# A change to a kernel

A Trainium2 kernel in Tile. Each change is traced through the code before it is run; then its result is given, and at the end why.

## The inputs

The reference program's inputs, by name, type and shape:

~~~text
L0_attn_x: float32 [32, 256, 128]
L0_attn_norm_gamma: float32 [128]
L0_attn_norm_beta: float32 [128]
L0_attn_in_w: float32 [128, 768]
L0_attn_in_b: float32 [768]
L0_attn_conv_w: float32 [256, 1, 3]
L0_attn_conv_b: float32 [256]
L0_attn_A_log: float32 [256, 64]
L0_attn_B_p: float32 [256, 64]
L0_attn_C_p: float32 [256, 64]
L0_attn_D_p: float32 [256]
L0_attn_out_w: float32 [256, 128]
L0_attn_out_b: float32 [128]
L0_ffn_gate_w: float32 [16, 128]
L0_ffn_Wg: float32 [16, 256, 128]
L0_ffn_Wu: float32 [16, 256, 128]
L0_ffn_Wd: float32 [16, 128, 256]
L0_ffn_Ws_g: float32 [256, 128]
L0_ffn_Ws_u: float32 [256, 128]
L0_ffn_Ws_d: float32 [128, 256]
L1_attn_qkv_w: float32 [128, 384]
L1_attn_qkv_b: float32 [384]
L1_attn_gate_w: float32 [128, 128]
L1_attn_gate_b: float32 [128]
L1_attn_ln_g: float32 [128]
L1_attn_ln_b: float32 [128]
L1_ffn_gate_w: float32 [128, 8]
L1_ffn_gate_b: float32 [8]
L1_ffn_w1: float32 [8, 128, 512]
L1_ffn_b1: float32 [8, 512]
L1_ffn_w2: float32 [8, 512, 128]
L1_ffn_b2: float32 [8, 128]
L1_ffn_ws1: float32 [128, 512]
L1_ffn_bs1: float32 [512]
L1_ffn_ws2: float32 [512, 128]
L1_ffn_bs2: float32 [128]
L2_attn_W_dq: float32 [128, 32]
L2_attn_W_uq: float32 [32, 128]
L2_attn_W_dkv: float32 [128, 32]
L2_attn_W_uk: float32 [32, 128]
L2_attn_W_uv: float32 [32, 128]
L2_attn_W_o: float32 [128, 128]
L2_ffn_base_W: float32 [128, 128]
L2_ffn_base_b: float32 [128]
L2_ffn_shared_A: float32 [16, 128]
L2_ffn_shared_B: float32 [128, 16]
L2_ffn_routed_A: float32 [6, 16, 128]
L2_ffn_routed_B: float32 [6, 128, 16]
L2_ffn_router_W: float32 [6, 128]
L2_ffn_router_b: float32 [6]
L3_attn_W_in: float32 [128, 128]
L3_attn_b_in: float32 [128]
L3_attn_W_out: float32 [128, 128]
L3_attn_b_out: float32 [128]
L3_attn_decay: float32 []
L3_attn_mix: float32 []
L3_ffn_in_proj_w: float32 [384, 128]
L3_ffn_in_proj_b: float32 [384]
L3_ffn_out_proj_w: float32 [128, 128]
L3_ffn_out_proj_b: float32 [128]
L3_ffn_ln1_g: float32 [128]
L3_ffn_ln1_b: float32 [128]
L3_ffn_ln2_g: float32 [128]
L3_ffn_ln2_b: float32 [128]
L3_ffn_w_group: float32 [128, 4]
L3_ffn_b_group: float32 [4]
L3_ffn_w_expert: float32 [4, 128, 2]
L3_ffn_b_expert: float32 [4, 2]
L3_ffn_w1: float32 [8, 128, 256]
L3_ffn_b1: float32 [8, 256]
L3_ffn_w2: float32 [8, 256, 128]
L3_ffn_b2: float32 [8, 128]
~~~

## The kernel

This version passes the check below. Parts that the changes do not touch are left out, as marked.

~~~python
from contextlib import ExitStack
import numpy as np
import concourse.bass as bass
import concourse.tile as tile
from concourse import mybir
# ... lines 6 to 11 stand in the diff
PSUM = bass.MemoryType.PSUM
DRAM = bass.MemoryType.DRAM
P = 128
NB, SEQ, D = 32, 256, 128
NT = NB * SEQ // P
NBLK = NT // 4
LN_EPS = 1e-5
NEG = -1e30
class Ctx:
    def __init__(self, tc, ins, es):
        self.tc, self.nc, self.ins = tc, tc.nc, ins
        nc = self.nc
        self.cp = es.enter_context(tc.tile_pool(name="persist", bufs=1))
        cp = self.cp
        self.x = cp.tile([P, NT, D], F32, name="x_sb")
        self.ident = cp.tile([P, P], F32, name="ident")
        make_identity(nc, self.ident)
        self.ones = cp.tile([1, P], F32, name="ones_row")
        nc.gpsimd.memset(self.ones, 1.0)
    def pool(self, es, name, bufs=1, space=None):
        kw = {} if space is None else {"space": space}
        return es.enter_context(self.tc.tile_pool(name=name, bufs=bufs, **kw))
    def load(self, pool, name, src=None, shape=None, eng=None):
        src = self.ins[name] if src is None else src
        t = pool.tile(list(shape or src.shape), F32, name=f"w_{name}")
# ... lines 37 to 42 left out
    def rsqrt(self, pool, v, tag):
        nc = self.nc
        shape = list(v.shape)
        r = pool.tile(shape, F32, name=f"r_{tag}")
        t = pool.tile(shape, F32, name=f"t_{tag}")
# ... lines 48 to 51 left out
        nc.vector.tensor_scalar(t, t, -0.5, 1.5, ALU.mult, ALU.add)
        nc.vector.tensor_mul(r, r, t)
        return r
    def ln_stats(self, pool, src, tag, double=False):
        nc = self.nc
        st = pool.tile([P, NT, 6], F32, name=f"st_{tag}")
        for j in range(NT):
            nc.vector.bn_stats(st[:, j, :], src[:, j, :])
        mean = pool.tile([P, NT], F32, name=f"mean_{tag}")
        dif = pool.tile([P, NT], F32, name=f"dif_{tag}")
        m2 = pool.tile([P, NT], F32, name=f"m2_{tag}")
        nc.vector.tensor_add(mean, st[:, :, 1], st[:, :, 4])
        nc.vector.tensor_scalar_mul(mean, mean, 0.5)
        nc.vector.tensor_sub(dif, st[:, :, 1], st[:, :, 4])
        nc.vector.tensor_mul(dif, dif, dif)
        nc.vector.tensor_add(m2, st[:, :, 2], st[:, :, 5])
        nc.vector.scalar_tensor_tensor(m2, dif, D / 4.0, m2, ALU.mult, ALU.add)
        ve = pool.tile([P, NT], F32, name=f"ve_{tag}")
        nc.vector.tensor_scalar(ve, m2, 1.0 / D, LN_EPS, ALU.mult, ALU.add)
        r = self.rsqrt(pool, ve, tag)
        if not double:
            return mean, r
        v2 = pool.tile([P, NT], F32, name=f"v2_{tag}")
        nc.vector.tensor_mul(v2, r, r)
        nc.vector.tensor_mul(v2, v2, m2)
        nc.vector.tensor_scalar(v2, v2, 1.0 / D, LN_EPS, ALU.mult, ALU.add)
        r2 = self.rsqrt(pool, v2, tag + "d")
        nc.vector.tensor_mul(r2, r2, r)
        return mean, r, r2
    def normed(self, out, j, mean, r, src=None):
        src = self.x if src is None else src
        self.nc.vector.tensor_scalar(
            out, src[:, j, :], mean[:, j : j + 1], r[:, j : j + 1], ALU.subtract, ALU.mult
        )
    def transpose4(self, ps, xn):
        for i in range(4):
            self.nc.tensor.transpose(ps[:, i * P : (i + 1) * P], xn[:, i, :], self.ident)
    def block_rows(self, pool, name, n):
        nc = self.nc
        m = pool.tile([P, n], F32, name=name)
        nc.vector.tensor_reduce(
            m, self.ident.rearrange("p (n k) -> p n k", n=n), axis=AX.X, op=ALU.add
        )
        return m
    def softmax(self, pool, out, lg):
        nc = self.nc
        n, k = lg.shape[1:]
        m = pool.tile([P, n], F32, name=f"sm_{n}")
        nc.vector.tensor_reduce(m, lg, axis=AX.X, op=ALU.max)
        nc.vector.tensor_sub(out, lg, m.unsqueeze(2).to_broadcast([P, n, k]))
        nc.scalar.activation(out, out, AF.Exp)
        nc.vector.tensor_reduce(m, out, axis=AX.X, op=ALU.add)
        nc.vector.reciprocal(m, m)
        nc.vector.tensor_mul(out, out, m.unsqueeze(2).to_broadcast([P, n, k]))
    def causal(self, pool, name="tri"):
# ... lines 107 to 109 left out
        nc.gpsimd.affine_select(
            out=m, in_=m, pattern=[[1, P]], compare_op=ALU.is_ge, fill=0.0, base=0,
            channel_multiplier=-1,
        )
        return m
    def top(self, pool, v, count):
        nc = self.nc
        n, k = v.shape[1:]
        beat = pool.tile([P, n, k, k], F32, name=f"beat{k}")
        nc.gpsimd.memset(beat, 0.0)
        for e in range(k):
            for lo, hi, op in ((0, e, ALU.is_gt), (e + 1, k, ALU.is_ge)):
                if lo < hi:
                    nc.vector.tensor_tensor(
                        beat[:, :, lo:hi, e], v[:, :, e : e + 1].to_broadcast([P, n, hi - lo]),
                        v[:, :, lo:hi], op,
                    )
        m = pool.tile([P, n, k], F32, name=f"top{k}")
        nc.vector.tensor_reduce(m, beat, axis=AX.X, op=ALU.add)
        nc.vector.tensor_scalar(m, m, count - 0.5, None, ALU.is_lt)
        return m
    def to_channels(self, dst, pp, wk, stats, affine=None):
        nc = self.nc
        for blk in range(NBLK):
            xn = wk.tile([P, 4, D], F32, name="xn")
            for i in range(4):
                self.normed(xn[:, i, :], 4 * blk + i, *stats)
            t = pp.tile([P, 512], F32, name="t")
            self.transpose4(t, xn)
            if affine is None:
                nc.scalar.copy(dst[:, blk, :], t)
            else:
                nc.scalar.activation(
                    dst[:, blk, :], t, AF.Identity, bias=affine[1], scale=affine[0]
                )
def l0_attn(K):
    nc, ins = K.nc, K.ins
    DI, NS, KW = 256, 64, 384
    GC = 4
    with ExitStack() as es:
        sp = K.pool(es, "a0", 1)
        wk = K.pool(es, "a0w", 2)
# ... lines 152 to 155 left out
        cols = K.load(sp, "a0_cols")
# ... lines 157 to 162 left out
        mean, r, r2 = K.ln_stats(sp, K.x, "a0", double=True)
# ... lines 164 to 173 left out
        nc.gpsimd.iota(
            tt, pattern=[[-1, SEQ]], base=SEQ - 1, channel_multiplier=0,
# ... lines 176 to 191 left out
        exps = impulse(0)
        with ExitStack() as ks:
# ... lines 194 to 210 left out
            for row, t in ((0, 0), (2, SEQ - 1)):
                nc.gpsimd.affine_select(
                    out=valid, in_=valid, pattern=[[1, SEQ]], compare_op=ALU.not_equal, fill=0.0,
                    base=-row * SEQ - t, channel_multiplier=SEQ,
                )
        with ExitStack() as ps:
            ps.enter_context(K.tc.issue_after(exps))
            pt = K.pool(ps, "a0pt", 2, PSUM)
            pu = K.pool(ps, "a0pu", 3, PSUM)
            for blk in range(NBLK):
                xn = wk.tile([P, 4, D], F32, name="xn")
# ... lines 222 to 233 left out
                for b in (2 * blk, 2 * blk + 1):
                    up = pu.tile([P, 2, DI], F32, name="up")
# ... lines 236 to 250 left out
        with ExitStack() as ps:
            tp = K.pool(ps, "a0tp", 4)
            py = K.pool(ps, "a0py", 3, PSUM)
            for g in range(DI // 8):
# ... lines 255 to 270 left out
                dst = u[:, g * 8 : g * 8 + 8].rearrange("p c h b -> p (c h b)")
# ... lines 272 to 324 left out
def l0_ffn(K):
# ... lines 326 to 328 left out
    with ExitStack() as es:
        sp = K.pool(es, "f0", 1)
        xn = sp.tile([P, NT, D], F32, name="xn")
# ... lines 332 to 337 left out
        mean, r = K.ln_stats(sp, K.x, "f0")
# ... lines 339 to 355 left out
        nc.gpsimd.iota(
            tok, pattern=[[P, 2]], base=0, channel_multiplier=1,
# ... lines 358 to 360 left out
        nc.gpsimd.iota(
            pos, pattern=[[1, SEQ]], base=0, channel_multiplier=0,
            allow_small_or_imprecise_dtypes=True,
        )
        with ExitStack() as ts:
            xp = K.pool(ts, "f0x", 1)
            wk = K.pool(ts, "f0w", 2)
            xnT = xp.tile([P, NBLK, 512], F32, name="xnT")
            sc = xp.tile([P, 2, NB, NE], F32, name="sc")
            with ExitStack() as ps:
                pt = K.pool(ps, "f0pt", 2, PSUM)
# ... lines 372 to 387 left out
            pt = K.pool(ts, "f0pt2", 1, PSUM)
# ... lines 389 to 514 left out
        with ExitStack() as ps:
            bw = K.pool(ps, "f0b", 2)
            pt = K.pool(ps, "f0bt", 2, PSUM)
# ... lines 518 to 521 left out
                put = bw.tile([P, 4, SEQ], F32, name="put")
# ... lines 523 to 540 left out
def l1_attn(K):
    nc, ins = K.nc, K.ins
    with ExitStack() as es:
        sp = K.pool(es, "a1", 1)
        wk = K.pool(es, "a1w", 3)
        w = K.load(sp, "a1_w")
        wq, wkk, wv, wg = (w[:, i * D : (i + 1) * D] for i in range(4))
        bv = K.load(sp, "a1_bv")
        cols = K.load(sp, "a1_cols")
        bq, bk, bg, gamma, beta = (cols[:, i : i + 1] for i in range(5))
        mean, _, r2 = K.ln_stats(sp, K.x, "a1", double=True)
        xnT = sp.tile([P, NBLK, 512], F32, name="xnT")
# ... lines 553 to 561 left out
        with ExitStack() as ps:
            pp = K.pool(ps, "a1pt", 2, PSUM)
# ... lines 564 to 573 left out
        with ExitStack() as ps:
            pq = K.pool(ps, "a1pq", 2, PSUM)
            pv = K.pool(ps, "a1pv", 2, PSUM)
            pa = K.pool(ps, "a1pa", 2, PSUM)
            po = K.pool(ps, "a1po", 2, PSUM)
            for blk in range(NBLK):
                qp = pq.tile([P, 512], F32, name="qp")
# ... lines 581 to 584 left out
                kb = kg[:, blk, :]
# ... lines 586 to 602 left out
                for b in range(2):
                    c = b * SEQ
                    at = pa.tile([P, 3, P], F32, name="at")
                    nc.tensor.matmul(
                        at[:, 0:2, :], k[:, c : c + P], q[:, c : c + SEQ], start=True, stop=True
                    )
                    nc.tensor.matmul(
                        at[:, 2, :], k[:, c + P : c + SEQ], q[:, c + P : c + SEQ],
                        start=True, stop=True,
                    )
                    a = wk.tile([P, 3, P], F32, name="a")
                    nc.vector.tensor_mul(a, at, mask)
                    o = po.tile([P, 2, D + 1], F32, name="o")
                    for h, tiles in ((0, ((0, 0),)), (1, ((1, 0), (2, 1)))):
                        for n, (i, sh) in enumerate(tiles):
                            nc.tensor.matmul(
                                o[:, h, :], a[:, i, :], v[:, 2 * b + sh, :],
                                start=n == 0, stop=n == len(tiles) - 1,
                            )
                    den = wk.tile([P, 2], F32, name="den")
                    nc.vector.tensor_scalar_add(den, o[:, :, D], 1e-6)
                    nc.vector.reciprocal(den, den)
                    for h in range(2):
                        xj = K.x[:, 4 * blk + 2 * b + h, :]
                        nc.vector.scalar_tensor_tensor(
                            xj, o[:, h, 0:D], den[:, h : h + 1], xj, ALU.mult, ALU.add
                        )
def l1_ffn(K):
# ... lines 631 to 633 left out
    with ExitStack() as es:
        sp = K.pool(es, "f1", 1)
# ... lines 636 to 646 left out
        mean, r = K.ln_stats(sp, K.x, "f1")
        xnT = sp.tile([P, NBLK, 512], F32, name="xnT")
        cmb = sp.tile([P, NT, NE + 1], F32, name="cmb")
        cmbT = sp.tile([NE + 1, NBLK, 512], F32, name="cmbT")
        nc.gpsimd.memset(cmb, 1.0)
        with ExitStack() as ps:
            wk = K.pool(ps, "f1w", 3)
            cp = K.pool(ps, "f1c", 1)
            pp = K.pool(ps, "f1pt", 2, PSUM)
            pl = K.pool(ps, "f1pl", 1, PSUM)
            K.to_channels(xnT, pp, wk, (mean, r))
            lp = pl.tile([P, NT, NE], F32, name="lp")
            nc.tensor.matmul(
                lp, K.ones, gate_b.unsqueeze(1).to_broadcast([1, NT, NE]), start=True, stop=False
            )
            for j in range(NT):
                nc.tensor.matmul(
                    lp[:, j, :], xnT[:, j // 4, j % 4 * P : (j % 4 + 1) * P], gate_w,
                    start=False, stop=j == NT - 1,
                )
            lg = cp.tile([P, NT, NE], F32, name="lg")
            nc.scalar.copy(lg, lp)
            top = K.top(cp, lg, 2)
            m = cp.tile([P, NT], F32, name="m")
            nc.vector.tensor_reduce(m, lg, axis=AX.X, op=ALU.max)
            nc.vector.tensor_sub(lg, lg, m.unsqueeze(2).to_broadcast([P, NT, NE]))
            nc.scalar.activation(lg, lg, AF.Exp)
            nc.vector.tensor_mul(lg, lg, top)
            nc.vector.tensor_reduce(m, lg, axis=AX.X, op=ALU.add)
            nc.vector.reciprocal(m, m)
            nc.vector.tensor_mul(
                cmb[:, :, 0:NE], lg, m.unsqueeze(2).to_broadcast([P, NT, NE])
            )
            for blk in range(NBLK):
                t = pp.tile([NE + 1, 512], F32, name="ct")
                for i in range(4):
                    nc.tensor.transpose(t[:, i * P : (i + 1) * P], cmb[:, 4 * blk + i, :], K.ident)
                nc.scalar.copy(cmbT[:, blk, :], t)
# ... lines 685 to 687 left out
        for e in range(NE + 1):
# ... lines 689 to 691 left out
            for blk in range(NBLK):
                h = hw.tile([P, FC, 512], F32, name="h")
                for c in range(FC):
                    hp = ph.tile([P, 512], F32, name="hp")
                    nc.tensor.matmul(
                        hp, w1[:, c * P : (c + 1) * P], xnT[:, blk, :], start=True, stop=True
                    )
                    nc.scalar.activation(
                        h[:, c, :], hp, AF.Gelu, bias=b1[:, e * FC + c : e * FC + c + 1]
# ... lines 701 to 704 left out
                        nc.tensor.matmul(
                            o[:, i, :], h[:, c, i * P : (i + 1) * P], w2[:, c, :],
                            start=c == 0, stop=c == FC - 1 and e < NE,
                        )
                    if e == NE:
                        nc.tensor.matmul(
                            o[:, i, :], cmbT[:, blk, i * P : (i + 1) * P], b2,
                            start=False, stop=True,
                        )
                if e == NE:
                    xb = K.x[:, 4 * blk : 4 * blk + 4, :]
                    nc.vector.tensor_add(xb, xb, o)
                    continue
                for i in range(4):
                    j = 4 * blk + i
                    nc.vector.scalar_tensor_tensor(
                        K.x[:, j, :], o[:, i, :], cmb[:, j, e : e + 1], K.x[:, j, :],
# ... lines 722 to 845 stand in the diff
                nc.tensor.transpose(t[:, g, :], o[:, g, h * P : (h + 1) * P], K.ident)
            heads = t.rearrange("p g (i c) -> p (g i) c", c=32)
            rec = wp.tile([P, HEADS], F32, name="rec")
            on = wp.tile([P, HEADS, HD], F32, name="on")
            nc.vector.reciprocal(rec, heads[:, :, ONE])
# ... lines 851 to 861 stand in the diff
                t, K.ones, bo.unsqueeze(1).to_broadcast([1, 2, P]), start=True, stop=False
            )
        for h in range(2):
            nc.tensor.matmul(
                t[:, h, :], oT[:, h * P : (h + 1) * P], wo,
                start=bo is None, stop=bo is None or h == 1,
# ... lines 868 to 914 stand in the diff
    NR = R * (NE + 1)
    with ExitStack() as es:
        sp = K.pool(es, "f2", 1)
        wk = K.pool(es, "f2w", 3)
        base = K.load(sp, "f2_base")
        down = K.load(sp, "f2_down")
        up = K.load(sp, "f2_up")
        rw = K.load(sp, "f2_router_w")
        rb = K.load(sp, "f2_router_b")
        mean, r = K.ln_stats(sp, K.x, "f2")
        xnT = sp.tile([P, NBLK, 512], F32, name="xnT")
        gate = sp.tile([P, NT, NE], F32, name="gate")
        with ExitStack() as ps:
            pp = K.pool(ps, "f2pt", 2, PSUM)
            pl = K.pool(ps, "f2pl", 1, PSUM)
            K.to_channels(xnT, pp, wk, (mean, r))
            lg = pl.tile([P, NT, NE], F32, name="lg")
            nc.tensor.matmul(
                lg, K.ones, rb.unsqueeze(1).to_broadcast([1, NT, NE]), start=True, stop=False
            )
            for j in range(NT):
                nc.tensor.matmul(
                    lg[:, j, :], xnT[:, j // 4, j % 4 * P : (j % 4 + 1) * P], rw,
                    start=False, stop=j == NT - 1,
                )
            K.softmax(sp, gate, lg)
        top = K.top(sp, gate, 2)
        nc.vector.tensor_mul(gate, gate, top)
        den = sp.tile([P, NT], F32, name="den")
        nc.vector.tensor_reduce(den, gate, axis=AX.X, op=ALU.add)
        nc.vector.tensor_scalar_add(den, den, 1e-6)
        nc.vector.reciprocal(den, den)
        nc.vector.tensor_mul(gate, gate, den.unsqueeze(2).to_broadcast([P, NT, NE]))
# ... lines 948 to 950 left out
        with ExitStack() as ps:
            ph = K.pool(ps, "f2ph", 2, PSUM)
            pp = K.pool(ps, "f2pp", 2, PSUM)
            po = K.pool(ps, "f2po", 2, PSUM)
            for blk in range(NBLK):
                hp = ph.tile([P, 4, NR], F32, name="hp")
                for i in range(4):
                    nc.tensor.matmul(
                        hp[:, i, :], xnT[:, blk, i * P : (i + 1) * P], down, start=True, stop=True
                    )
                h = hs[blk % 2]
                nc.scalar.copy(h[:, :, 0:R], hp[:, :, 0:R])
                g = gate[:, 4 * blk : 4 * blk + 4, :].unsqueeze(3).to_broadcast([P, 4, NE, R])
                nc.vector.tensor_mul(
                    h[:, :, R:NR].rearrange("p i (e r) -> p i e r", r=R),
                    hp[:, :, R:NR].rearrange("p i (e r) -> p i e r", r=R), g,
                )
                t = pp.tile([NR + 1, 512], F32, name="t")
                for i in range(4):
                    nc.tensor.transpose(t[:, i * P : (i + 1) * P], h[:, i, :], K.ident)
                hT = wk.tile([NR + 1, 512], F32, name="hT")
                nc.scalar.copy(hT, t)
                o = po.tile([P, 4, D], F32, name="o")
                for i in range(4):
                    s = slice(i * P, (i + 1) * P)
                    nc.tensor.matmul(o[:, i, :], xnT[:, blk, s], base, start=True, stop=False)
                    nc.tensor.matmul(o[:, i, :], hT[:, s], up, start=False, stop=True)
                xb = K.x[:, 4 * blk : 4 * blk + 4, :]
                nc.vector.tensor_add(xb, xb, o)
def l3_attn(K):
    nc, ins = K.nc, K.ins
    with ExitStack() as es:
        sp = K.pool(es, "a3", 1)
        wk = K.pool(es, "a3w", 3)
# ... lines 985 to 989 left out
        mean, r = K.ln_stats(sp, K.x, "a3")
# ... lines 991 to 993 left out
        nc.vector.tensor_scalar(rest, dm[:, 1:2], -1.0, 1.0, ALU.mult, ALU.add)
        nc.vector.tensor_scalar(w_now, w_in, dm[:, 1:2], None, ALU.mult)
        nc.vector.tensor_scalar(w_old, w_in, rest, None, ALU.mult)
        decay = sp.tile([P, SEQ], F32, name="decay")
        nc.vector.tensor_copy(decay, dm[:, 0:1].to_broadcast([P, SEQ]))
        xnT = [sp.tile([P, 2, SEQ + 1], F32, name=f"xnT{i}") for i in range(3)]
        for t in xnT:
            nc.gpsimd.memset(t[:, :, 0:1], 0.0)
        pp = K.pool(es, "a3pt", 2, PSUM)
        ph = K.pool(es, "a3ph", 2, PSUM)
        po = K.pool(es, "a3po", 2, PSUM)
        for blk in range(NBLK):
            xn = wk.tile([P, 4, D], F32, name="xn")
            for i in range(4):
                K.normed(xn[:, i, :], 4 * blk + i, mean, r)
            t = pp.tile([P, 512], F32, name="t")
            K.transpose4(t, xn)
            xt = xnT[blk % 3]
            nc.scalar.copy(xt[:, :, 1 : SEQ + 1], t.rearrange("p (b s) -> p b s", b=2))
            hp = ph.tile([P, 512], F32, name="hp")
            nc.tensor.matmul(hp, w_now, xt[:, :, 1 : SEQ + 1], start=True, stop=False)
            nc.tensor.matmul(hp, w_old, xt[:, :, 0:SEQ], start=False, stop=True)
            h = wk.tile([P, 2, SEQ], F32, name="h")
            nc.scalar.activation(h.rearrange("p b s -> p (b s)"), hp, AF.Relu, bias=b_in)
            st = wk.tile([P, 2, SEQ], F32, name="st")
            for b in range(2):
                nc.vector.tensor_tensor_scan(
                    st[:, b, :], decay, h[:, b, :], 0.0, ALU.mult, ALU.add
                )
            o = po.tile([P, 4, D], F32, name="o")
            nc.tensor.matmul(
                o, K.ones, b_out.unsqueeze(1).to_broadcast([1, 4, D]), start=True, stop=False
            )
            for i in range(4):
                nc.tensor.matmul(
                    o[:, i, :], st[:, i // 2, i % 2 * P : (i % 2 + 1) * P], w_out,
                    start=False, stop=i == 3,
                )
            xb = K.x[:, 4 * blk : 4 * blk + 4, :]
            nc.vector.tensor_add(xb, xb, o)
def l3_ffn(K):
    nc, ins = K.nc, K.ins
    NG, NE, F = 4, 8, 256
    FC = F // P
# ... lines 1038 to 1047 stand in the diff
                K.transpose4(t, y[:, 4 * blk : 4 * blk + 4, :])
# ... lines 1049 to 1065 stand in the diff
                K.load(ew, "f3_w1", ins["f3_w1"][e]),
                K.load(ew, "f3_w2", ins["f3_w2"][e].rearrange("(c p) d -> p c d", p=P), [P, FC, D]),
            )
        nxt = expert(0)
        ln = K.load_bcast(sp, "f3_ln", 4 * D).rearrange("p (n d) -> p n d", n=4)
        gate_w = K.load(sp, "f3_gate_w")
        gate_b = K.load(sp, "f3_gate_b")
        b1 = K.load(sp, "f3_b1")
        b2 = K.load(sp, "f3_b2")
        def affine(t, i):
            n = t.shape[1]
            nc.gpsimd.tensor_mul(t, t, ln[:, i : i + 1, :].to_broadcast([P, n, D]))
            nc.gpsimd.tensor_add(t, t, ln[:, i + 1 : i + 2, :].to_broadcast([P, n, D]))
        cmb = sp.tile([P, NT, NE], F32, name="cmb")
        with ExitStack() as ps:
            gp = K.pool(ps, "f3g", 1)
            pp = K.pool(ps, "f3pg", 2, PSUM)
            pl = K.pool(ps, "f3pl", 1, PSUM)
            mean, r = K.ln_stats(gp, y, "f3a")
            for blk in range(NBLK):
                for j in range(4 * blk, 4 * blk + 4):
                    K.normed(y[:, j, :], j, mean, r, src=y)
                affine(y[:, 4 * blk : 4 * blk + 4, :], 0)
            channels(pp)
            n = NT // 2
            bank = pl.tile([P, 2, 512], F32, name="ge")
            ge = bank[:, :, 0 : n * (NG + NE)].rearrange("p h (n e) -> p h n e", n=n)
            for h in range(2):
                nc.tensor.matmul(
                    ge[:, h], K.ones, gate_b.unsqueeze(1).to_broadcast([1, n, NG + NE]),
                    start=True, stop=False,
                )
                for j in range(n):
                    t = h * n + j
                    nc.tensor.matmul(
                        ge[:, h, j, :], xnT[:, t // 4, t % 4 * P : (t % 4 + 1) * P], gate_w,
                        start=False, stop=j == n - 1,
                    )
            lg = gp.tile([P, NT, NG], F32, name="lg")
            le = gp.tile([P, NT, NE], F32, name="le")
            for h in range(2):
                nc.scalar.copy(lg[:, h * n : (h + 1) * n, :], ge[:, h, :, 0:NG])
                nc.scalar.copy(le[:, h * n : (h + 1) * n, :], ge[:, h, :, NG:])
# ... lines 1109 to 1111 left out
            nc.vector.tensor_mul(lg, lg, K.top(gp, lg, 1))
            nc.vector.tensor_mul(le2, le2, K.top(gp, le2, 1))
            nc.vector.tensor_mul(
                cmb.rearrange("p n (g e) -> p (n g) e", e=2), le2,
                lg.rearrange("p n g -> p (n g)").unsqueeze(2).to_broadcast([P, NT * NG, 2]),
# ... lines 1117 to 1119 left out
            for blk in range(NBLK):
                t = pp.tile([NE, 512], F32, name="ct")
                for i in range(4):
                    nc.tensor.transpose(t[:, i * P : (i + 1) * P], cmb[:, 4 * blk + i, :], K.ident)
                cT = cw.tile([NE, 512], F32, name="cT")
                nc.scalar.copy(cT, t)
# ... lines 1126 to 1132 left out
        with ExitStack() as ps:
# ... lines 1134 to 1136 left out
            for e in range(NE):
# ... lines 1138 to 1140 left out
                for blk in range(NBLK):
                    h = hw.tile([P, FC, 512], F32, name="h")
                    for c in range(FC):
                        hp = ph.tile([P, 512], F32, name="hp")
                        nc.tensor.matmul(
                            hp, w1[:, c * P : (c + 1) * P], xnT[:, blk, :], start=True, stop=True
                        )
                        nc.scalar.activation(
                            h[:, c, :], hp, AF.Relu, bias=b1[:, e * FC + c : e * FC + c + 1]
# ... lines 1150 to 1157 left out
                    for i in range(4):
                        j = 4 * blk + i
                        nc.vector.scalar_tensor_tensor(
                            y[:, j, :], o[:, i, :], cmb[:, j, e : e + 1], y[:, j, :],
                            ALU.mult, ALU.add,
                        )
        mean, r = K.ln_stats(sp, y, "f3b")
        for blk in range(NBLK):
            yb = y[:, 4 * blk : 4 * blk + 4, :]
            xb = K.x[:, 4 * blk : 4 * blk + 4, :]
            for j in range(4 * blk, 4 * blk + 4):
                K.normed(y[:, j, :], j, mean, r, src=y)
# ... lines 1170 to 1172 left out
def build(tc, ins, out, stages=None):
    with ExitStack() as es:
        K = Ctx(tc, ins, es)
# ... lines 1176 to 1181 left out
        for f in STAGES if stages is None else stages:
            f(K)
        dst = out.rearrange("(j p) d -> p j d", p=P)
        for i in range(8):
            (nc.sync if i % 2 == 0 else nc.scalar).dma_start(
                dst[:, i * 8 : i * 8 + 8, :], K.x[:, i * 8 : i * 8 + 8, :]
            )
def layout(i):
    def col(*vs):
        return np.ascontiguousarray(
            np.concatenate([np.asarray(v).reshape(-1, P).T for v in vs], axis=1)
        )
    def row(v):
        return np.asarray(v).reshape(1, -1)
    L = {"x": np.asarray(i["L0_attn_x"]).reshape(NB * SEQ, D)}
    a = {k[8:]: np.asarray(v) for k, v in i.items() if k.startswith("L0_attn_")}
    L["a0_in_w"] = a["in_w"]
    L["a0_in_bu"] = row(a["in_b"][:256])
    L["a0_cols"] = col(a["norm_gamma"], a["norm_beta"], a["in_b"][256:], a["D_p"])
    L["a0_conv_w"] = a["conv_w"][:, 0, :].T
    L["a0_conv_b"] = row(a["conv_b"])
    L["a0_A"], L["a0_B"], L["a0_C"] = a["A_log"], a["B_p"], a["C_p"]
    L["a0_out_w"], L["a0_out_b"] = a["out_w"], row(a["out_b"])
    a = {k[7:]: np.asarray(v) for k, v in i.items() if k.startswith("L0_ffn_")}
    L["f0_gate_w"] = a["gate_w"].T
    L["f0_wsg"], L["f0_wsu"], L["f0_wsd"] = a["Ws_g"].T, a["Ws_u"].T, a["Ws_d"].T
    for n in ("wg", "wu", "wd"):
        L["f0_" + n] = a[n.capitalize()].transpose(0, 2, 1)
    a = {k[8:]: np.asarray(v) for k, v in i.items() if k.startswith("L1_attn_")}
    L["a1_w"] = np.concatenate([a["qkv_w"], a["gate_w"]], axis=1)
    L["a1_cols"] = col(a["qkv_b"][:256], a["gate_b"], a["ln_g"], a["ln_b"])
    L["a1_bv"] = row(a["qkv_b"][256:])
    a = {k[7:]: np.asarray(v) for k, v in i.items() if k.startswith("L1_ffn_")}
    L["f1_gate_w"], L["f1_gate_b"] = a["gate_w"], row(a["gate_b"])
    L["f1_w1"] = np.concatenate([a["w1"], a["ws1"][None]])
# ... lines 1217 to 1230 stand in the diff
    L["f2_down"] = np.concatenate([a["shared_A"], a["routed_A"].reshape(-1, D)]).T
    L["f2_up"] = np.concatenate(
        [a["shared_B"].T, a["routed_B"].transpose(0, 2, 1).reshape(-1, D), row(a["base_b"])]
    )
    L["f2_router_w"], L["f2_router_b"] = a["router_W"].T, row(a["router_b"])
    a = {k[8:]: np.asarray(v) for k, v in i.items() if k.startswith("L3_attn_")}
    L["a3_w_in"], L["a3_w_out"] = a["W_in"].T, a["W_out"].T
    L["a3_b_in"], L["a3_b_out"] = col(a["b_in"]), row(a["b_out"])
    L["a3_dm"] = row(np.stack([a["decay"], a["mix"]]))
# ... lines 1240 to 1248 stand in the diff
        [a["w_group"], a["w_expert"].transpose(1, 0, 2).reshape(D, -1)], axis=1
    )
    L["f3_gate_b"] = row(np.concatenate([a["b_group"], a["b_expert"].reshape(-1)]))
    L["f3_w1"], L["f3_b1"] = a["w1"], col(a["b1"])
    L["f3_w2"], L["f3_b2"] = a["w2"], a["b2"]
    return {k: np.ascontiguousarray(v) for k, v in L.items()}
def kernel(**inputs):
    import concourse.bacc as bacc
    from concourse.bass_utils import run_bass_kernel_spmd
    nc = bacc.Bacc("TRN2", target_bir_lowering=False, num_devices=1)
    arrays = layout(inputs)
    ins = {
        n: nc.dram_tensor(f"in_{n}", a.shape, mybir.dt.from_np(a.dtype), kind="ExternalInput").ap()
        for n, a in arrays.items()
    }
    out = nc.dram_tensor("out_0", (NB * SEQ, D), F32, kind="ExternalOutput").ap()
    with tile.TileContext(nc) as tc:
        build(tc, ins, out)
    r = run_bass_kernel_spmd(nc, [{f"in_{n}": a for n, a in arrays.items()}], core_ids=[0])
    return r.results[0]["out_0"].reshape(NB, SEQ, D)
~~~

## The check

Each version is built for the chip and then run in the instruction-level simulator with its race detector on. The run must end, and the outputs must be finite and agree with the reference within bounds. A version can fail by a data race, a semaphore race, a deadlock, NaN or inf, wrong values, a read of memory that it has not written, or a refusal by the build. The simulator fills memory that was never written with NaN and refuses most reads of bytes that still belong to an earlier tile. Tile gives a tile its slot at its first write; tiles of one tag take their slots in the order in which the code first writes them, while other ready work may be reordered; a deadlock over slots is found when the kernel is built. The race detector takes semaphore waits and drains, with what follows from them, as order. Queue order serves between TensorE's matmuls and transposes, except in the row-tile case below; on another engine it does not order a compute instruction's write after an earlier compute instruction's read, whatever the distance. It also counts as data races, when nothing orders them, two engines on one PSUM bank and 32-partition quadrant, reads included; two matmuls from different row tiles of one tiling mode into one bank and quadrant; and two Pool instructions in which different Q7 cores both read or both write the same 16 partitions, the cores being counted from each operand's start partition. A wait on an engine's compute instruction covers its earlier compute instructions. Most reads of SBUF or PSUM bytes last written under another tensor's name are refused, padding included.

## Change 1, to the kernel above

~~~diff
--- before.py
+++ after.py
@@ -6,6 +6,7 @@
 from concourse.masks import make_identity
 F32 = mybir.dt.float32
 BF16 = mybir.dt.bfloat16
+F32R = mybir.dt.float32r
 AF = mybir.ActivationFunctionType
 ALU = mybir.AluOpType
 AX = mybir.AxisListType
@@ -722,124 +723,173 @@
                         ALU.mult, ALU.add,
                     )
 HEADS, HD = 16, 8
+PAIRS = HEADS // 2
 ONE = HD
-def attention(K, es, tag, xnT, wq, wk, wv, qb, kb, bv, wo, bo, dst, causal):
+LEAD = 12
+RING = 4
+def attention(K, es, tag, rows, wq, wk, wv, qb, kb, bv, wo, bo, dst, causal):
     nc = K.nc
     sp = K.pool(es, tag + "s", 1)
-    qp = K.pool(es, tag + "q", 2)
-    wp = K.pool(es, tag + "w", 3)
-    tp = K.pool(es, tag + "t", 10)
-    ps = K.pool(es, tag + "ps", 3, PSUM)
+    xp = K.pool(es, tag + "x", 2)
+    hp = K.pool(es, tag + "h", 2)
+    qk = K.pool(es, tag + "qk", RING)
+    wp = K.pool(es, tag + "w", 2)
+    ep = K.pool(es, tag + "e", 4)
+    dp = K.pool(es, tag + "d", 3, DRAM)
+    ps = K.pool(es, tag + "ps", 2, PSUM)
     pt = K.pool(es, tag + "pt", 2, PSUM)
     pa = K.pool(es, tag + "pa", 1, PSUM)
-    pm = K.pool(es, tag + "pm", 2, PSUM)
-    val = [sp.tile([P, 2, HEADS, 32], F32, name=f"val{i}") for i in range(2)]
+    pm = K.pool(es, tag + "pm", 1, PSUM)
+    val = [sp.tile([P, 2, HEADS, 32], F32, name=f"val{i}") for i in range(RING)]
     for v in val:
         nc.gpsimd.memset(v, 0.0)
         nc.gpsimd.memset(v[:, :, :, ONE : ONE + 1], 1.0)
-    tiles = [(0, 0), (1, 0), (1, 1)] if causal else [(0, 0), (0, 1), (1, 0), (1, 1)]
-    used = len(tiles) * P
+    keys = [sp.tile([P, PAIRS, SEQ], F32R, name=f"k{i}") for i in range(RING)]
+    for k in keys:
+        for j in range(2):
+            nc.gpsimd.memset(k[64 * j + 32 : 64 * j + 34].bitcast(F32), 1.0)
+    nh = 3 if causal else 4
+    used = nh * P
     spans = [(0, P), (P, used)] if causal else [(0, SEQ), (SEQ, used)]
-    turned = sorted(tiles, key=lambda t: (t[1], t[0]))
     if causal:
         eye = sp.tile([P, P], BF16, name="eye")
         nc.vector.tensor_copy(eye, K.ident)
         hide = sp.tile([P, used], BF16, name="hide")
         nc.gpsimd.memset(hide, 0.0)
-        for n, (h, kh) in enumerate(tiles):
-            if h == kh:
-                t = hide[:, n * P : (n + 1) * P]
-                nc.gpsimd.affine_select(
-                    out=t, in_=t, pattern=[[-1, P]], compare_op=ALU.is_ge, fill=NEG, base=0,
-                    channel_multiplier=1,
-                )
-    q_of, k_of, out_of, exps, turns = {}, {}, {}, {}, {}
-    def project(blk):
-        q = qp.tile([P, 4, 512], F32, name="q")
-        k = qp.tile([P, 4, 512], F32, name="k")
-        for g in range(4):
-            for w, bias, y in ((wq, qb, q), (wk, kb, k)):
-                t = pm.tile([P, 512], F32, name="m")
-                nc.tensor.matmul(
-                    t, w[:, g * P : (g + 1) * P], xnT[:, blk, :], start=True, stop=True
-                )
-                if bias is not None:
-                    nc.vector.tensor_scalar_add(y[:, g, :], t, bias[:, g : g + 1])
-                elif y is q:
-                    nc.scalar.copy(y[:, g, :], t)
-                else:
-                    nc.vector.tensor_copy(y[:, g, :], t)
-        q_of[blk], k_of[blk] = q, k
-    def project_v(b):
+        for n in (0, 2):
+            t = hide[:, n * P : (n + 1) * P]
+            nc.gpsimd.affine_select(
+                out=t, in_=t, pattern=[[-1, P]], compare_op=ALU.is_ge, fill=NEG, base=0,
+                channel_multiplier=1,
+            )
+    q_of, tops, exps, out_of = {}, {}, {}, {}
+    def prepare(b):
+        x = rows(b)
+        t = pm.tile([P, SEQ], F32, name="m")
+        for h in range(2):
+            nc.tensor.transpose(t[:, h * P : (h + 1) * P], x[:, h, :], K.ident)
+        xT = xp.tile([P, SEQ], F32, name="xT")
+        nc.scalar.copy(xT, t)
+        q_of[b] = qk.tile([P, PAIRS, SEQ], F32R, name="q")
+        t = pm.tile([P, 2, SEQ], F32, name="m")
+        for i, (w, bias, to) in enumerate(((wq, qb, q_of[b]), (wk, kb, keys[b % RING]))):
+            nc.tensor.matmul(t[:, i, :], w, xT, start=True, stop=True)
+            half = [hp.tile([P, SEQ], F32R, name=f"half{n}") for n in range(2)]
+            hi, lo = half
+            if bias is None:
+                nc.scalar.copy(hi, t[:, i, :])
+                nc.vector.tensor_sub(lo, t[:, i, :], hi.bitcast(F32))
+            else:
+                nc.scalar.activation(hi, t[:, i, :], AF.Identity, bias=bias)
+                nc.vector.scalar_tensor_tensor(
+                    lo, t[:, i, :], bias, hi.bitcast(F32), ALU.add, ALU.subtract
+                )
+            d = dp.tile([2, 2, P, SEQ], F32, name=f"d{i}")
+            for n in range(2):
+                nc.sync.dma_start(
+                    (d[n] if i == 0 else d[:, n]).rearrange("r p s -> p r s"),
+                    half[n].bitcast(F32).unsqueeze(1).to_broadcast([P, 2, SEQ]),
+                )
+            d = d.rearrange("m n (c j p) s -> j (m n c) p s", j=2, p=PAIRS)
+            for j in range(2):
+                nc.sync.dma_start(to[64 * j : 64 * j + 4 * HD].bitcast(F32), d[j])
         t = pm.tile([P, 2, P], F32, name="m")
         if bv is not None:
             nc.tensor.matmul(
                 t, K.ones, bv.unsqueeze(1).to_broadcast([1, 2, P]), start=True, stop=False
             )
         for h in range(2):
-            o = b % 2 * SEQ + h * P
             nc.tensor.matmul(
-                t[:, h, :], xnT[:, b // 2, o : o + P], wv,
+                t[:, h, :], xT[:, h * P : (h + 1) * P], wv,
                 start=bv is None, stop=bv is None or h == 1,
             )
-        nc.vector.tensor_copy(
-            val[b % 2][:, :, :, 0:HD], t.rearrange("p h (n c) -> p h n c", c=HD)
+        nc.scalar.copy(val[b % RING][:, :, :, 0:HD], t.rearrange("p h (n c) -> p h n c", c=HD))
+    def maxima(b, p):
+        q, k = q_of[b], keys[b % RING]
+        if p == 0:
+            tops[b] = wp.tile([P, 3 if causal else 2, 2, PAIRS], F32, name="top")
+        s = ps.tile([P, 2, 512], F32, name="s")
+        if causal:
+            for j in range(2):
+                nc.tensor.matmul(s[:, j, 0:used], eye, hide, start=True, stop=False)
+        for h, (lo, hi) in enumerate(spans):
+            for j in range(2):
+                r = slice(64 * j, 64 * j + 4 * HD)
+                nc.tensor.matmul(
+                    s[:, j, lo:hi], q[r, p, h * P : (h + 1) * P], k[r, p, 0 : hi - lo],
+                    start=not causal, stop=not causal or h == 1,
+                )
+        n = 3 if causal else 2
+        nc.vector.tensor_reduce(
+            tops[b][:, :, :, p].rearrange("q h j -> q j h"),
+            s[:, :, 0:used].rearrange("q j (h k) -> q j h k", h=n), axis=AX.X, op=ALU.max,
+            negate=True,
         )
-    def scores(b, n):
-        g, r, o = n // 4, 32 * (n % 4), b % 2 * SEQ
-        q, k = q_of[b // 2][r : r + HD, g], k_of[b // 2][r : r + HD, g]
-        s = ps.tile([P, used], F32, name="s")
+    def lower(b):
+        top = tops.pop(b)
         if causal:
-            nc.tensor.matmul(s, eye, hide, start=True, stop=False)
-        for h, (lo, hi) in enumerate(spans):
-            nc.tensor.matmul(
-                s[:, lo:hi], q[:, o + h * P : o + (h + 1) * P], k[:, o : o + hi - lo],
-                start=not causal, stop=not causal or h == 1,
-            )
-        top = wp.tile([P, 2], F32, name="top")
+            nc.vector.tensor_tensor(top[:, 1], top[:, 1], top[:, 2], ALU.min)
+        cut = wp.tile([P, 2, 2, HEADS], F32, name="cut")
+        high = wp.tile([P, 2, HEADS], F32R, name="high")
+        top = top[:, 0:2].rearrange("q h j p -> q h (j p)")
+        nc.vector.tensor_copy(high, top)
+        nc.vector.tensor_copy(cut[:, :, 0, :], high.bitcast(F32))
+        nc.vector.tensor_sub(cut[:, :, 1, :], top, high.bitcast(F32))
+        t = pm.tile([2 * HEADS, 2, P], F32, name="m")
+        for h in range(2):
+            nc.tensor.transpose(
+                t[:, h, :], cut[:, h].rearrange("q i n -> q (i n)"), K.ident
+            )
+        row = wp.tile([2 * HEADS, SEQ], F32R, name="row")
+        nc.vector.tensor_copy(row, t.rearrange("n h q -> n (h q)"))
+        for i in range(2):
+            for j in range(2):
+                r = i * HEADS + j * PAIRS
+                at = 64 * j + 4 * HD + i
+                nc.sync.dma_start(
+                    q_of[b][at : at + 1].bitcast(F32).rearrange("o p s -> (o p) s"),
+                    row[r : r + PAIRS].bitcast(F32),
+                )
+    def weights(b, p):
+        q, k = q_of[b], keys[b % RING]
+        e = ep.tile([P, 2, used], F32, name="e")
+        for j in range(2):
+            r = slice(64 * j, 64 * j + 4 * HD + 2)
+            t = pt.tile([P, used], F32, name="t")
+            for kh in range(2):
+                late = kh * P if causal else 0
+                nc.tensor.matmul(
+                    t[:, kh * SEQ : kh * SEQ + SEQ - late], k[r, p, kh * P : (kh + 1) * P],
+                    q[r, p, late:SEQ], start=True, stop=True,
+                )
+            nc.scalar.activation(e[:, j, :], t, AF.Exp)
         if causal:
-            for h, (lo, hi) in enumerate(spans):
-                nc.vector.tensor_reduce(
-                    top[:, h : h + 1], s[:, lo:hi], axis=AX.X, op=ALU.max, negate=True
-                )
-        else:
-            nc.vector.tensor_reduce(
-                top, s.rearrange("p (h k) -> p h k", h=2), axis=AX.X, op=ALU.max, negate=True
-            )
-        e = wp.tile([P, used], F32, name="e")
-        for h, (lo, hi) in enumerate(spans):
-            nc.scalar.activation(e[:, lo:hi], s[:, lo:hi], AF.Exp, bias=top[:, h : h + 1])
-        exps[b, n] = e
-    def turn(b, n):
-        e = exps.pop((b, n))
-        t = pt.tile([P, used], F32, name="t")
-        for to, tile_ in enumerate(turned):
-            at = tiles.index(tile_)
-            nc.tensor.transpose(
-                t[:, to * P : (to + 1) * P], e[:, at * P : (at + 1) * P], K.ident
-            )
-        y = tp.tile([P, used], F32, name="eT")
-        if n % 4 == 3:
-            nc.scalar.copy(y, t)
-        else:
-            nc.vector.tensor_copy(y, t)
-        turns[n % 4] = y
+            for kh in range(2):
+                d = e[:, :, kh * SEQ : kh * SEQ + P]
+                nc.gpsimd.affine_select(
+                    out=d, in_=d, pattern=[[0, 2], [1, P]], compare_op=ALU.is_ge, fill=0.0,
+                    base=0, channel_multiplier=-1,
+                )
+        exps[p % 4] = e
     def values(b, g):
         if g == 0:
-            out_of[b] = qp.tile([P, 4, SEQ], F32, name="out")
-        o = pa.tile([P, SEQ], F32, name="o")
+            out_of[b] = xp.tile([P, 4, SEQ], F32, name="out")
+        if g % 2 == 0:
+            out_of[b, 0] = pa.tile([P, 2, SEQ], F32, name="o")
+        o = out_of[b, 0][:, g % 2]
         for kh in range(2):
             late = kh * P if causal else 0
             for i in range(4):
                 nc.tensor.matmul(
-                    o[32 * i : 32 * i + 32, late:SEQ], val[b % 2][:, kh, 4 * g + i, :],
-                    turns[i][:, kh * SEQ : kh * SEQ + SEQ - late],
+                    o[32 * i : 32 * i + 32, late:SEQ], val[b % RING][:, kh, 4 * g + i, :],
+                    exps[(2 * g + i // 2) % 4][:, i % 2, kh * SEQ : kh * SEQ + SEQ - late],
                     start=kh == 0, stop=kh == 1, tile_position=(0, 32 * i),
                 )
-        nc.scalar.copy(out_of[b][:, g, :], o)
+        if g % 2:
+            nc.scalar.copy(out_of[b][:, g - 1 : g + 1, :], out_of.pop((b, 0)))
     def finish(b):
         o = out_of.pop(b)
-        t2 = pm.tile([P, SEQ], F32, name="m")
+        oT = wp.tile([P, SEQ], F32, name="oT")
         for h in range(2):
             t = pm.tile([P, 4, P], F32, name="m")
             for g in range(4):
@@ -851,11 +901,9 @@
             nc.vector.tensor_mul(
                 on, heads[:, :, 0:HD], rec.unsqueeze(2).to_broadcast([P, HEADS, HD])
             )
-            nc.tensor.transpose(
-                t2[:, h * P : (h + 1) * P], on.rearrange("p n c -> p (n c)"), K.ident
-            )
-        oT = wp.tile([P, SEQ], F32, name="oT")
-        nc.scalar.copy(oT, t2)
+            t2 = pm.tile([P, P], F32, name="m")
+            nc.tensor.transpose(t2, on.rearrange("p n c -> p (n c)"), K.ident)
+            nc.scalar.copy(oT[:, h * P : (h + 1) * P], t2)
         t = pm.tile([P, 2, P], F32, name="m")
         if bo is not None:
             nc.tensor.matmul(
@@ -868,47 +916,62 @@
             )
         y = dst[:, 2 * b : 2 * b + 2, :]
         nc.vector.tensor_add(y, y, t)
-    total = NB * HEADS
-    project(0)
-    project_v(0)
-    for t in range(total + 3):
-        b, n = divmod(t, HEADS)
-        if t < total:
-            scores(b, n)
-        if 0 <= t - 2 < total and (t - 2) % 4 == 3:
-            values((t - 2) // HEADS, (t - 2) % HEADS // 4)
-        if 0 <= t - 1 < total:
-            turn((t - 1) // HEADS, (t - 1) % HEADS)
-        if n == 4 and b:
-            finish(b - 1)
-        if n == 12 and b + 1 < NB:
-            project_v(b + 1)
-            if b % 2:
-                project(b // 2 + 1)
+    total = NB * PAIRS
+    prepare(0)
+    prepare(1)
+    prepare(2)
+    prepare(3)
+    for t in range(-LEAD, total + 3):
+        a = t + LEAD
+        if a < total:
+            maxima(a // PAIRS, a % PAIRS)
+            if a % PAIRS == PAIRS - 1:
+                lower(a // PAIRS)
+        if 0 <= t < total:
+            weights(t // PAIRS, t % PAIRS)
+            if t % PAIRS == PAIRS - 1 and t // PAIRS + RING < NB:
+                prepare(t // PAIRS + RING)
+        v = t - 2
+        if 0 <= v < total and v % 2:
+            values(v // PAIRS, v % PAIRS // 2)
+        f = t - 4
+        if f >= 0 and f % PAIRS == PAIRS - 1:
+            finish(f // PAIRS)
     finish(NB - 1)
 def l2_attn(K):
     nc, ins = K.nc, K.ins
     DC = 32
     with ExitStack() as es:
         sp = K.pool(es, "a2", 1)
+        xw = K.pool(es, "a2x", 2)
         wo = K.load(sp, "a2_wo")
-        wq = sp.tile([P, 4 * P], F32, name="wq")
-        wk = sp.tile([P, 4 * P], F32, name="wk")
-        wv = sp.tile([P, P], F32, name="wv")
-        xnT = sp.tile([P, NBLK, 512], F32, name="xnT")
+        w = sp.tile([P, 3, P], F32, name="wqkv")
         mean, r = K.ln_stats(sp, K.x, "a2")
         with ExitStack() as ps:
-            wp = K.pool(ps, "a2w", 2)
-            pp = K.pool(ps, "a2p", 2, PSUM)
+            wp = K.pool(ps, "a2w", 1)
+            pp = K.pool(ps, "a2p", 1, PSUM)
             up = K.load(wp, "a2_up")
             down = K.load(wp, "a2_down", ins["a2_down"].rearrange("n r d -> r n d"), [DC, 2, D])
-            for w, i, c in ((wq, 0, 0), (wk, 1, 4 * P), (wv, 1, 8 * P)):
-                n = w.shape[1]
-                t = pp.tile([P, n], F32, name="t")
-                nc.tensor.matmul(t, down[:, i, :], up[:, c : c + n], start=True, stop=True)
-                nc.vector.tensor_scalar_mul(w, t, HD**-0.5 if w is wq else 1.0)
-            K.to_channels(xnT, pp, wp, (mean, r))
-        attention(K, es, "a2", xnT, wq, wk, wv, None, None, None, wo, None, K.x, True)
+            t = pp.tile([P, 3, P], F32, name="t")
+            for n, i in ((0, 0), (1, 1), (2, 1)):
+                nc.tensor.matmul(
+                    t[:, n, :], down[:, i, :], up[:, n * P : (n + 1) * P], start=True, stop=True
+                )
+            nc.vector.tensor_scalar_mul(w[:, 0, :], t[:, 0, :], HD**-0.5)
+            nc.vector.tensor_copy(w[:, 1:3, :], t[:, 1:3, :])
+        def rows(b):
+            xn = xw.tile([P, 2, D], F32, name="xn")
+            for i in range(2):
+                j = 2 * b + i
+                nc.gpsimd.tensor_scalar(
+                    xn[:, i, :], K.x[:, j, :], mean[:, j : j + 1], r[:, j : j + 1],
+                    ALU.subtract, ALU.mult,
+                )
+            return xn
+        attention(
+            K, es, "a2", rows, w[:, 0, :], w[:, 1, :], w[:, 2, :], None, None, None, wo, None,
+            K.x, True,
+        )
 def l2_ffn(K):
     nc, ins = K.nc, K.ins
     NE, R = 6, 16
@@ -1038,10 +1101,6 @@
     with ExitStack() as es:
         sp = K.pool(es, "f3", 1)
         y = sp.tile([P, NT, D], F32, name="y")
-        mean, r = K.ln_stats(sp, K.x, "f3")
-        for j in range(NT):
-            K.normed(y[:, j, :], j, mean, r)
-        xnT = sp.tile([P, NBLK, 512], F32, name="xnT")
         def channels(pp):
             for blk in range(NBLK):
                 t = pp.tile([P, 512], F32, name="t")
@@ -1049,17 +1108,25 @@
                 nc.scalar.copy(xnT[:, blk, :], t)
         with ExitStack() as ps:
             wp = K.pool(ps, "f3w", 1)
+            mean, r = K.ln_stats(wp, K.x, "f3")
+            def rows(b):
+                for j in (2 * b, 2 * b + 1):
+                    nc.gpsimd.tensor_scalar(
+                        y[:, j, :], K.x[:, j, :], mean[:, j : j + 1], r[:, j : j + 1],
+                        ALU.subtract, ALU.mult,
+                    )
+                return y[:, 2 * b : 2 * b + 2, :]
             qkv = K.load(wp, "f3_qkv")
-            wq, wk, wv = qkv[:, 0 : 4 * P], qkv[:, 4 * P : 8 * P], qkv[:, 8 * P :]
+            wq, wk, wv = qkv[:, 0:P], qkv[:, P : 2 * P], qkv[:, 2 * P :]
             wo = K.load(wp, "f3_wo")
             cols = K.load(wp, "f3_cols")
             bv, bo = K.load(wp, "f3_bv"), K.load(wp, "f3_bo")
-            qb, kb = cols[:, 0:4], cols[:, 4:8]
+            qb, kb = cols[:, 0:1], cols[:, 1:2]
             nc.vector.tensor_scalar_mul(wq, wq, HD**-0.5)
             nc.vector.tensor_scalar_mul(qb, qb, HD**-0.5)
-            with ExitStack() as pt:
-                channels(K.pool(pt, "f3pt", 2, PSUM))
-            attention(K, ps, "f3", xnT, wq, wk, wv, qb, kb, bv, wo, bo, y, False)
+            attention(K, ps, "f3", rows, wq, wk, wv, qb, kb, bv, wo, bo, y, False)
+        sp = K.pool(es, "f3m", 1)
+        xnT = sp.tile([P, NBLK, 512], F32, name="xnT")
         ew = K.pool(es, "f3e", 2)
         def expert(e):
             return (
@@ -1217,14 +1284,13 @@
     L["f1_w2"] = np.concatenate([a["w2"], a["ws2"][None]])
     L["f1_b1"] = col(a["b1"], a["bs1"])
     L["f1_b2"] = np.concatenate([a["b2"], row(a["bs2"])])
-    def padded(w):
+    def paired(w):
         w = np.asarray(w)
-        p = np.zeros((w.shape[0], HEADS, 32), w.dtype)
-        p[:, :, :HD] = w.reshape(-1, HEADS, HD)
-        return p.reshape(w.shape[0], HEADS * 32)
+        w = w.reshape(w.shape[0], PAIRS, 2, HD).transpose(0, 3, 2, 1)
+        return w.reshape(w.shape[0], HEADS * HD)
     a = {k[8:]: np.asarray(v) for k, v in i.items() if k.startswith("L2_attn_")}
     L["a2_down"] = np.stack([a["W_dq"].T, a["W_dkv"].T])
-    L["a2_up"] = np.concatenate([padded(a["W_uq"]), padded(a["W_uk"]), a["W_uv"]], axis=1)
+    L["a2_up"] = np.concatenate([paired(a["W_uq"]), paired(a["W_uk"]), a["W_uv"]], axis=1)
     L["a2_wo"] = a["W_o"]
     a = {k[7:]: np.asarray(v) for k, v in i.items() if k.startswith("L2_ffn_")}
     L["f2_base"] = a["base_W"].T
@@ -1240,9 +1306,9 @@
     a = {k[7:]: np.asarray(v) for k, v in i.items() if k.startswith("L3_ffn_")}
     w, b = a["in_proj_w"].T, row(a["in_proj_b"])
     L["f3_qkv"] = np.concatenate(
-        [padded(w[:, :D]), padded(w[:, D : 2 * D]), w[:, 2 * D :]], axis=1
+        [paired(w[:, :D]), paired(w[:, D : 2 * D]), w[:, 2 * D :]], axis=1
     )
-    L["f3_cols"] = col(padded(b[:, :D]), padded(b[:, D : 2 * D]))
+    L["f3_cols"] = col(paired(b[:, :D]), paired(b[:, D : 2 * D]))
     L["f3_bv"], L["f3_wo"], L["f3_bo"] = b[:, 2 * D :], a["out_proj_w"].T, row(a["out_proj_b"])
     L["f3_ln"] = row(np.stack([a["ln1_g"], a["ln1_b"], a["ln2_g"], a["ln2_b"]]))
     L["f3_gate_w"] = np.concatenate(
~~~

### Trace

1. Hunks, in the diff's order.
- A dtype name `F32R` is added.
- `attention` is rewritten. The new pools are x, h, qk (4), w, e (4), a DRAM pool, and PSUM pools ps (2), pt (2), pa (1), pm (1). `val` and `keys` are persistent rings of RING=4 tiles.
- `prepare` replaces `project` and `project_v`. `maxima`, `lower` and `weights` replace `scores` and `turn`. `values` and `finish` are altered, and the driving loop has LEAD=12.
- `l2_attn` gets one weight tile and a `rows` callback on Pool.
- `l3_ffn` gets `rows` and 1-column biases, and `xnT` moves to pool "f3m".
- `layout` uses `paired` in place of `padded`.

2. PSUM count. `s` is [P, 2, 512] fp32, which is 4096 bytes or 2 banks, times 2 bufs = 4. `t` in pt has at most 512 fp32, so 1 bank, times 2 = 2. `o` [P, 2, 256] is 1 bank and "m" is 1 bank. The total is 8 of 8. In `l2_attn`, pool "a2p" closes before `attention` opens its pools. The sum fits.

3. Do row tiles collide? `maxima` uses rows 64j..64j+32, and its output `s[:, j, lo:hi]` lies in bank j of the tile, so the row tiles at 0 and 64 write different banks. `weights` uses 34 rows from 0 or 64, and each j takes its own `t` from pt. With two bufs, j keeps one slot, and an Exp read separates successive users. No pair shares a bank.

4. Layout of the split operands. `paired` orders columns as (c, j, p) with head 2p+j. `d.rearrange("m n (c j p) s -> j (m n c) p s")` has c=8, so 2·2·8 = 32 rows, equal to 4*HD. For q, `d[n]` puts the half on axis m. For k, `d[:, n]` puts it on axis n. Rows are q: hi,hi,lo,lo and k: hi,lo,hi,lo, so all four products are summed. The strides merge: n has 128·S = 8·16·S and m has 256·S. This is correct arithmetic.

5. The maximum rows. `tensor_reduce` with `negate=True` gives -max, and in the causal case chunks 1 and 2 join by `ALU.min`, which is right. `cut` has (i, n) = 32 columns, and row i*16+j*8+p goes to q partition 64j+32+i, pair p. `keys` holds 1.0 in partitions 32, 33, 96 and 97, so the score gets -max as a high and a low part. `lower(b)` is issued at t = 8b-5, and `weights(b, 0)` at t = 8b. All 34 rows are written before the first read.

6. One view there is unusual: `q_of[b][at : at + 1]...rearrange("o p s -> (o p) s")` makes an SBUF destination whose dim 0 is 8 steps of 256 elements inside one partition. The Trainium skill says a DMA takes the partition from dim 0. It does not say how a merged size-1 partition dim is lowered. This stays a risk of refusal or misplacement, not established from the printed lines.

7. Operands. Pool `tensor_scalar` in both `rows` reads and writes SBUF only. `affine_select` on `e` is also SBUF. `lo` takes one PSUM tensor and one SBUF tensor on Vector. The `val` copy on Scalar reads PSUM. The DMAs use equal dtypes through `bitcast(F32)`, so there is no cast on the SP queue. Whether the builder accepts F32R operands filled through such casts is not shown.

8. Ring of `exps`. `weights(p)` stores into `exps[p % 4]`. `values(g)` runs at t = 2g+3 and reads pairs 2g and 2g+1, while the newest written is 2g+3. That is four live tiles against ep's 4 bufs. The next `e` at t = 2g+4 comes after the reader, so no stale tile and no slot cycle arise.

9. Rings of `q` and `keys`. `prepare(b+4)` is called at t = 8b+7, directly after `weights(b, 7)`, the last reader of `q_of[b]` and `keys[b % 4]`. `maxima` then is at a = 8b+19, that is batch b+2, prepared already. Both rings hold.

10. Does the same hold for `val`, the third thing `prepare` overwrites? It writes `nc.scalar.copy(val[b % RING][:, :, :, 0:HD], ...)`. Its reader is `values`, delayed by `v = t - 2`. First trips for b=0:
- t=3: v=1, `values(0, 0)`.
- t=5: v=3, `values(0, 1)`.
- t=7: `weights(0, 7)`. The test `t % PAIRS == PAIRS - 1 and t // PAIRS + RING < NB` is 7 == 7 and 4 < 32, so `prepare(4)` runs and writes `val[4 % 4]` = `val[0]`. Only after it, in the same trip, v=5 gives `values(0, 2)`, reading `val[0]`.
- t=9: v=7, `values(0, 3)`, reading `val[0]` again.
So groups 2 and 3 of batch 0, heads 8 to 15, multiply batch 0's exponentials with batch 4's values.

11. Could tile renaming save this? `val` is a list of four tiles made once from `sp` with bufs=1, not a fresh `tile()` per batch. Tile keeps dependencies in code order: the copy of `prepare(4)` waits for `values(0, 1)`, and `values(0, 2)` waits for that copy. The order is fully synchronised, so there is no race. The data are simply those of the later batch.

12. Middle and last trips. For b=13, t=111 calls `prepare(17)` on `val[1]`, followed by v=109, `values(13, 2)`, and then v=111 at t=113, `values(13, 3)`. For b=27, t=223 calls `prepare(31)`. For b=28, 28+4 < 32 is false, so batches 28 to 31 are right. Batches 0 to 27 lose half their heads in both `l2_attn` and `l3_ffn`.

13. Is the error masked? Column ONE stays 1.0, as `prepare` writes only 0:HD, so the denominators are right and everything is finite. The outputs of heads 8 to 15 are averages over unrelated sequences' values. They pass through `wo` into `K.x` and `y`, and the error is comparable to the head outputs themselves.

14. Remaining places. `o` in pa: each quadrant's `start` at g odd clears bits only after the g even group is complete, and one copy evacuates both. `out` has 2 bufs: batch b+1's tile is first written after t = 8b+11, the trip of `finish(b)`. `finish` takes `t2` after `on` has consumed `t`, so pm's single buffer does not cycle. The causal Exp of masked scores is finite for moderate scores and is then filled with 0.

15. Weighing. The early overwrite of `val` is certain on every schedule and gives finite wrong numbers. Ahead of it in time would only be a build refusal over the merged partition view or the F32R casts, both possible but unsupported by the lines. The forecast is wrong values.

Verdict before the run: it gives wrong values (chance of passing: 4 in 100).

### Result

The version was refused by the build.

~~~text
ValueError: I-12270: neuron-cc cannot compile the DMA traced at kernel.py:849. Its destination access pattern on q_12066 is [[256, 8], [1, 256]] ([step, count] in elements, after Bass reshaped it to match the other side), starting at element 65536. Dim 0 has a step of 256, but dim 0 on SB visits partitions, which are 2048 elements apart in this tensor. To stay inside one partition, make that partition dim 0 with a count of 1 and put the steps in later dims, for example tile[p : p + 1, :].rearrange("o (a b) -> o a b", b=...). To visit several partitions, step a multiple of 2048 elements, or issue one DMA for each step of dim 0.
  line 1333, in kernel: r = run_bass_kernel_spmd(nc, [{f"in_{n}": a for n, a in arrays.items()}], core_ids=[0])
~~~

## Trying a fix

Step 6 raised this view as a risk. In `lower`, `rearrange("o p s -> (o p) s")` turns one partition of `q` into `[[256, 8], [1, 256]]`. Start 65536 is 32 * 2048, so `at` is 32 with i = j = 0. Dim 0 steps one pair, 256 elements, where a partition is 2048 apart. The change added this copy, and all four (i, j) share the slip. Source dim 0 walks eight partitions, so the layouts must meet outside SBUF. One DRAM tile serves as `d` does: `row` goes out whole, and each j loads two partitions of eight pairs, dim 0 stepping 2048. Steps 10 to 12 also hold: `prepare` overwrites `val` before its last readers. It must follow the last `values` of the batch, which costs no further ring slot.

~~~diff
--- before.py
+++ after.py
@@ -843,12 +843,10 @@
         row = wp.tile([2 * HEADS, SEQ], F32R, name="row")
         nc.vector.tensor_copy(row, t.rearrange("n h q -> n (h q)"))
-        for i in range(2):
-            for j in range(2):
-                r = i * HEADS + j * PAIRS
-                at = 64 * j + 4 * HD + i
-                nc.sync.dma_start(
-                    q_of[b][at : at + 1].bitcast(F32).rearrange("o p s -> (o p) s"),
-                    row[r : r + PAIRS].bitcast(F32),
-                )
+        d = dp.tile([2 * HEADS, SEQ], F32, name="d2")
+        nc.sync.dma_start(d, row.bitcast(F32))
+        d = d.rearrange("(i j p) s -> j i p s", j=2, p=PAIRS)
+        for j in range(2):
+            at = 64 * j + 4 * HD
+            nc.sync.dma_start(q_of[b][at : at + 2].bitcast(F32), d[j])
     def weights(b, p):
         q, k = q_of[b], keys[b % RING]
@@ -930,9 +928,9 @@
         if 0 <= t < total:
             weights(t // PAIRS, t % PAIRS)
-            if t % PAIRS == PAIRS - 1 and t // PAIRS + RING < NB:
-                prepare(t // PAIRS + RING)
         v = t - 2
         if 0 <= v < total and v % 2:
             values(v // PAIRS, v % PAIRS // 2)
+            if v % PAIRS == PAIRS - 1 and v // PAIRS + RING < NB:
+                prepare(v // PAIRS + RING)
         f = t - 4
         if f >= 0 and f % PAIRS == PAIRS - 1:
~~~

Both sides of each new DMA put real partitions or DRAM in dim 0, so the refusal should go. `prepare(b + 4)` moves to t = 8b + 9, after `values(b, 3)`, and eleven trips before `maxima` first needs it at t = 8b + 20. PSUM and SBUF totals stay. The new DRAM tag adds 32 KiB tiles. What remains is a fault hidden by the refusal: F32R operands filled through bitcasts, or precision. Chance of passing: 77 in 100.

The patched version produced NaN or inf.

~~~text
NonfiniteError: dt.float32@t_12316_set:[[384, 128], [1, 384]]_acted has 208 nonfinite elements, 0.4231770833333333%
~~~

### A second try, on top of the first

The first cause held: the refusal is gone, and a fault it hid now shows. The message names an activation result on `t_12316`, 128 partitions of 384 columns, the causal `t` of `weights`, read by `AF.Exp`. 208 of 49152 elements are not finite. `lower` takes its maximum over scores to which `maxima` added `hide`, so it bounds only keys up to the query. `weights` computes both diagonal blocks unmasked. A later key may exceed that bound by more than fp32 `Exp` can hold, about 88, and `affine_select` writes its zero only afterwards. Step 14 assumed moderate scores. Here the mask is put before `Exp`: a transposed `hide`, added by a matmul with `eye` as in `maxima`, gives exp(-1e30) = 0 and makes the late select needless. The non-causal call has no hidden keys.

~~~diff
--- before.py
+++ after.py
@@ -756,11 +756,13 @@
         nc.vector.tensor_copy(eye, K.ident)
         hide = sp.tile([P, used], BF16, name="hide")
-        nc.gpsimd.memset(hide, 0.0)
-        for n in (0, 2):
-            t = hide[:, n * P : (n + 1) * P]
-            nc.gpsimd.affine_select(
-                out=t, in_=t, pattern=[[-1, P]], compare_op=ALU.is_ge, fill=NEG, base=0,
-                channel_multiplier=1,
-            )
+        veil = sp.tile([P, used], BF16, name="veil")
+        for y, sign in ((hide, 1), (veil, -1)):
+            nc.gpsimd.memset(y, 0.0)
+            for n in (0, 2):
+                t = y[:, n * P : (n + 1) * P]
+                nc.gpsimd.affine_select(
+                    out=t, in_=t, pattern=[[-sign, P]], compare_op=ALU.is_ge, fill=NEG, base=0,
+                    channel_multiplier=sign,
+                )
     q_of, tops, exps, out_of = {}, {}, {}, {}
     def prepare(b):
@@ -855,18 +857,13 @@
             r = slice(64 * j, 64 * j + 4 * HD + 2)
             t = pt.tile([P, used], F32, name="t")
+            if causal:
+                nc.tensor.matmul(t, eye, veil, start=True, stop=False)
             for kh in range(2):
                 late = kh * P if causal else 0
                 nc.tensor.matmul(
                     t[:, kh * SEQ : kh * SEQ + SEQ - late], k[r, p, kh * P : (kh + 1) * P],
-                    q[r, p, late:SEQ], start=True, stop=True,
+                    q[r, p, late:SEQ], start=not causal, stop=not causal or kh == 1,
                 )
             nc.scalar.activation(e[:, j, :], t, AF.Exp)
-        if causal:
-            for kh in range(2):
-                d = e[:, :, kh * SEQ : kh * SEQ + P]
-                nc.gpsimd.affine_select(
-                    out=d, in_=d, pattern=[[0, 2], [1, P]], compare_op=ALU.is_ge, fill=0.0,
-                    base=0, channel_multiplier=-1,
-                )
         exps[p % 4] = e
     def values(b, g):
~~~

In `veil` row k keeps zero where q >= k and holds -1e30 elsewhere, in columns 0 to 127 and 256 to 383, the diagonal blocks of `t`. Hidden scores become about -1e30 before `Exp`; visible ones gain an exact zero and stay under the maximum. `veil` costs 768 bytes per partition and no PSUM. The matmul mix is that of `maxima`. Wrong values from precision or a race in the later stages remain possible. Chance of passing: 83 in 100.

The patched version passed the check.

The run confirms the three repairs together, none alone; the patched version was not run on a chip. It cures the fault and gives up the direct copies from `row` to `q`, two trips of `prepare`'s lead and the late select. "so the layouts must meet outside SBUF" is false: the message allows one DMA per step. `prepare` "must follow" the last `values` is too strong: a longer `val` ring also serves. "stay under the maximum": the largest equals it, up to rounding.

## Why change 1 failed

The deciding rule is in the message and in the Trainium skill's DMA page: on SBUF, dim 0 of an access pattern visits partitions, and later dims stay inside one. A size-1 partition dim merged with a free dim breaks it. Before the change, `attention` issued no DMA.

The trace's second fault has its own rule: a tile of a hand-made ring may be rewritten only after the code of its last reader, because Tile keeps the order in which the code writes the accesses. Before, `project_v(b + 1)` ran at n = 12, long after batch b - 1's last `values`.

The run showed a third: a bound taken over masked scores holds only for the scores that the mask left in. Before, `Exp` read the same `s` that held `hide` and gave `top`. In the change, `Exp` read scores formed a second time without it. The check refuses the inf where `Exp` writes it; the runs do not show whether the zero fill would have kept it out of the output.

On a chip. The build refuses this version, so no program exists and nothing reaches a chip.

The trace in hindsight. Step 6 quoted the right view and its "8 steps of 256 elements inside one partition". It then left it as "not established from the printed lines", and step 15 ranked it as "possible but unsupported by the lines". The shape of `q` and the dim-0 rule it had just cited already decided it. A build refusal also precedes any value fault.

Steps 10 to 12 trace a second fault correctly. Its effect on values was not run alone. The patched version lacks it, since `prepare` now follows group 3's `values`.

Step 14's remark that the causal Exp of masked scores is finite "for moderate scores" was an assumption about the data, and the first try's run refuted it. Step 13's "everything is finite" and step 15's "finite wrong numbers" rested on the same assumption: the `Exp` result that the run refused comes from lines that change 1 already had. That try's forecast named F32R operands and precision as what remained, and did not test this assumption.

To carry over. For a DMA with a view on SBUF, above all where a `rearrange` merges a size-1 partition dim with a free dim, write out the [step, count] list. Unless dim 0 has a count of 1, its step must be a multiple of the tensor's elements per partition; check this before weighing any fault that only a run could show. Where `Exp` relies on a maximum, check that the maximum covers every score that `Exp` reads unmasked.
